# A change to a kernel

A Trainium2 kernel in raw Bass. Each change is traced through the code before it is run; then its result is given, and at the end why.

## The inputs

From the reference program:

~~~python
kernel_name = 'mk_vit_tower_d2_tok_img768_r4_d5325d'
~~~

The reference program's inputs, by name, type and shape:

~~~text
x: float32 [2, 32, 128, 128]
L0_tok_conv_w: float32 [128, 32, 8, 8]
L0_tok_conv_b: float32 [128]
L0_tok_ln1_g: float32 [2, 128]
L0_tok_ln1_b: float32 [2, 128]
L0_tok_qkv_w: float32 [2, 128, 1536]
L0_tok_out_w: float32 [2, 512, 128]
L0_tok_out_b: float32 [2, 128]
L0_tok_ln2_g: float32 [2, 128]
L0_tok_ln2_b: float32 [2, 128]
L0_tok_ff1_w: float32 [2, 128, 512]
L0_tok_ff1_b: float32 [2, 512]
L0_tok_ff2_w: float32 [2, 512, 128]
L0_tok_ff2_b: float32 [2, 128]
L0_tok_lnf_g: float32 [128]
L0_tok_lnf_b: float32 [128]
L0_tok_head_w: float32 [128, 192]
L0_tok_head_b: float32 [192]
L0_attn_w_in: float32 [768, 192]
L0_attn_w_conv: float32 [384, 1, 4]
L0_attn_b_conv: float32 [384]
L0_attn_w_xproj: float32 [44, 384]
L0_attn_w_dt: float32 [384, 12]
L0_attn_b_dt: float32 [384]
L0_attn_A_log: float32 [384, 16]
L0_attn_D_param: float32 [384]
L0_attn_w_out: float32 [192, 384]
L0_attn_w_norm: float32 [192]
L0_ffn_Wg: float32 [128, 192]
L0_ffn_e_bias: float32 [128]
L0_ffn_W_gate_up: float32 [128, 192, 928]
L0_ffn_W_down: float32 [128, 464, 192]
L0_ffn_Wsg: float32 [192, 928]
L0_ffn_Wsu: float32 [192, 928]
L0_ffn_Wsd: float32 [928, 192]
L1_attn_ln_gamma: float32 [192]
L1_attn_ln_beta: float32 [192]
L1_attn_wq: float32 [12, 64, 192]
L1_attn_wk: float32 [12, 64, 192]
L1_attn_xi: float32 [768, 192]
L1_ffn_switch_w: float32 [192, 8]
L1_ffn_switch_b: float32 [8]
L1_ffn_w1: float32 [8, 192, 768]
L1_ffn_b1: float32 [8, 768]
L1_ffn_w2: float32 [8, 768, 192]
L1_ffn_b2: float32 [8, 192]
~~~

## The kernel

This version passes the check below. Parts that the changes do not touch are left out, as marked.

~~~python
from contextlib import ExitStack
import numpy as np
import concourse.bass as bass
from concourse import mybir
from concourse.alu_op_type import AluOpType as ALU
fp32 = mybir.dt.float32
f32r = mybir.dt.float32r
u32 = mybir.dt.uint32
ACT = mybir.ActivationFunctionType
AX = mybir.AxisListType
P = 128
BATCH, SEQ = 2, 256
NT = BATCH * SEQ
T = NT // P
TB = SEQ // P
D = 192
DK, DC = 96, 2
EPS = 1e-5
BANK = 512
class Shared:
    def __init__(self, nc, ctx):
        self.nc = nc
        self.h = ctx.enter_context(nc.sbuf_tensor("h", [P, T, D], fp32))
        self.u = ctx.enter_context(nc.sbuf_tensor("u", [P, T, D], fp32))
        self.uT = ctx.enter_context(nc.sbuf_tensor("uT", [DK, DC, NT], fp32))
        self.ident = ctx.enter_context(nc.sbuf_tensor("ident", [P, P], fp32))
        self.ones = ctx.enter_context(nc.sbuf_tensor("ones", [P, P], fp32))
        self.neghalf = ctx.enter_context(nc.sbuf_tensor("neghalf", [P, T], fp32))
        self.stats = ctx.enter_context(nc.sbuf_tensor("stats", [P, T, 6], fp32))
        self.mv = ctx.enter_context(nc.sbuf_tensor("mv", [P, T, 2], fp32))
        self.var = ctx.enter_context(nc.sbuf_tensor("var", [P, T], fp32))
        self.rstd = ctx.enter_context(nc.sbuf_tensor("rstd", [P, T], fp32))
        self.ps = ctx.enter_context(nc.psum_tensor("ps", [P, 8, BANK], fp32))
        self.stage_semaphores = []
    def stage_semaphore(self, name):
        self.stage_semaphores.append(self.nc.alloc_semaphore(name))
        return self.stage_semaphores[-1]
    def end_stage(self):
        self.nc.clear_and_free_semaphores(self.stage_semaphores)
        self.stage_semaphores = []
        self.nc.all_engine_barrier()
def setup_stage(nc, s):
    consts_set = s.stage_semaphore("consts_set")
    with nc.Block() as block:
        @block.gpsimd
        def _(pool):
            pool.memset(s.ident[:, :], 0.0).then_inc(consts_set, 1)
            pool.memset(s.ones[:, :], 1.0).then_inc(consts_set, 1)
            pool.memset(s.neghalf[:, :], -0.5).then_inc(consts_set, 1)
            pool.wait_ge(consts_set, 3)
            pool.affine_select(out=s.ident[:, :], in_=s.ident[:, :], compare_op=ALU.not_equal,
                               fill=1.0, base=0, pattern=[[-1, P]], channel_multiplier=1)
def ln_vector(dve, s, y, x, n, var_ready, rstd_ready):
# ... lines 54 to 61 left out
    for t in range(T):
        last = dve.tensor_scalar(y[:, t, :], x[:, t, :], s.mv[:, t, 0:1], s.rstd[:, t:t + 1],
                                 ALU.subtract, ALU.mult)
    return last
def ln_pool(pool, s, n, var_ready, rstd_ready):
    pool.wait_ge(var_ready, n + 1)
    pool.tensor_tensor(s.rstd[:, :], s.var[:, :], s.neghalf[:, :], ALU.pow).then_inc(rstd_ready, 1)
def transpose_u(pe, s):
    for c in range(DC):
        for t in range(T):
            last = pe.transpose(s.ps[0:DK, c, t * P:(t + 1) * P], s.u[:, t, c * DK:(c + 1) * DK],
                                s.ident[:, :])
    return last
TD = 128
HEADS, DH = 8, 64
INNER = HEADS * DH
IC = INNER // P
KC = 2048 // P
FM = 512
FC = FM // P
LAYERS = 2
def tok_stage(nc, s, a):
    ctx = ExitStack()
    with ctx:
        def sb(name, shape):
            return ctx.enter_context(nc.sbuf_tensor(name, shape, fp32))
        def sem(name):
            return s.stage_semaphore(name)
# ... lines 90 to 117 left out
        ps = s.ps
# ... lines 119 to 151 left out
        with nc.Block() as block:
            @block.sync
            def _(sp):
                patch_v = a["patches"].rearrange("(k p) t -> p k t", p=P)
                conv_v = a["conv_w"].rearrange("(k p) d -> p k d", p=P)
                for g in range(4):
                    lot = slice(g * KC // 4, (g + 1) * KC // 4)
                    sp.dma_start(conv_w[:, lot, :], conv_v[:, lot, :]).then_inc(patch_in[g], 16)
                    sp.dma_start(patches[:, lot, :], patch_v[:, lot, :]).then_inc(patch_in[g], 16)
                sp.dma_start(conv_b[:, :], a["conv_b"]).then_inc(head_in, 16)
                sp.dma_start(lnf[:, :], a["tok_lnf"]).then_inc(head_in, 16)
# ... lines 163 to 173 left out
            def _(pool):
                pool.memset(ctxT[:, :, :, :], 0.0).then_inc(ctx_zeroed, 1)
                with pool.Fori(0, 2 * LAYERS + 1) as n:
                    ln_pool(pool, s, n, var_ready, rstd_ready)
# ... lines 178 to 190 left out
                def transpose_y(n):
                    pe.wait_ge(y_ready, n + 1)
                    for t in range(T):
                        last = pe.transpose(ps[:, 0, t * P:(t + 1) * P], y[:, t, :], s.ident[:, :])
                    last.then_inc(y_transposed, 1)
                    pe.wait_ge(yT_ready, n + 1)
# ... lines 197 to 266 left out
            def _(dve):
# ... lines 268 to 271 left out
                def normalise(n, gain, shift):
                    ln_vector(dve, s, y, x, n, var_ready, rstd_ready).then_inc(y_ready, 1)
                    dve.wait_ge(y_transposed, n + 1)
                    dve.tensor_scalar(yT[:, :], ps[:, 0, :], gain, shift, ALU.mult, ALU.add).then_inc(yT_ready, 1)
                with dve.Fori(0, LAYERS) as l:
# ... lines 277 to 282 left out
                    for t in range(T):
                        bank = ps[:, (5 + t) % 8, :].rearrange("p (h d) -> p h d", h=HEADS)
                        dve.wait_ge(q_scores, l * T + t + 1)
                        dve.reduce_max(qmax[:, t, :], bank, AX.X)
                        dve.drain()
                        dve.tensor_tensor(q[:, t, :].rearrange("p (h d) -> p h d", h=HEADS), bank,
                                          qmax[:, t, :].unsqueeze(2).broadcast_to((P, HEADS, DH)),
                                          ALU.subtract).then_inc(q_shifted, 1)
                    for t in range(T):
                        head = q[:, t, :].rearrange("p (h d) -> p h d", h=HEADS)
# ... lines 293 to 334 left out
            def _(act):
                with act.Fori(0, LAYERS) as l:
                    for c in range(IC):
                        act.wait_ge(k_max, l * IC + c + 1)
                        for b in range(BATCH):
                            last = act.activation(kT[:, c, b * SEQ:(b + 1) * SEQ], ps[:, 1 + c, b * SEQ:(b + 1) * SEQ],
                                                  ACT.Exp, bias=kneg[:, c, b:b + 1], accum_out=ksum[:, c, b:b + 1])
                        last.then_inc(k_exp, 1)
                    for t in range(T):
                        act.wait_ge(q_shifted, l * T + t + 1)
                        act.activation(q[:, t, :], q[:, t, :], ACT.Exp).then_inc(q_exp, 1)
                    for t in range(T):
                        act.wait_ge(v_product, l * T + t + 1)
                        act.copy(v[:, t, :], ps[:, 1 + t, :]).then_inc(v_ready, 1)
                    for m in range(FC):
                        act.wait_ge(hid_product, l * FC + m + 1)
                        act.activation(hidT[:, m, :], ps[:, 1 + m, :], ACT.Gelu, bias=cols[:, 4 + m:5 + m]).then_inc(hid_ready, 1)
DIN = 2 * D
MC = DIN // P
NS = 16
KW = 4
R = (D + 15) // 16
PAD = KW - 1
def mamba_stage(nc, s, a):
    ctx = ExitStack()
    with ctx:
        def sb(name, shape):
            return ctx.enter_context(nc.sbuf_tensor(name, shape, fp32))
        def sem(name):
            return s.stage_semaphore(name)
# ... lines 365 to 387 left out
        bc_dram = nc.dram_tensor("bc_rows", [2 * NS, NT], fp32).ap()
        ps = s.ps
# ... lines 390 to 416 left out
        with nc.Block() as block:
# ... lines 418 to 435 left out
            def _(pool):
                pool.memset(xp[:, :, :, 0:PAD], 0.0).then_inc(pad_zeroed, 1)
                for n in range(2):
                    ln_pool(pool, s, n, var_ready, rstd_ready)
            @block.tensor
            def _(pe):
# ... lines 442 to 450 left out
                pe.wait_ge(xc_ready, MC)
                for bank, lo, hi in ((0, 0, R), (1, R, R + 2 * NS)):
                    for c in range(MC):
                        last = pe.matmul(ps[0:hi - lo, bank, :], lhsT=w_x[:, c, lo:hi], rhs=xc[:, c, :],
                                         start=(c == 0), stop=(c == MC - 1))
                    last.then_inc(dbc_product, 1)
# ... lines 457 to 549 left out
            def _(act):
                act.wait_ge(weights_in, 7 * 16)
                for c in range(MC):
                    act.wait_ge(conv_done, c + 1)
                    act.activation(xc[:, c, :], xc[:, c, :], ACT.Silu, bias=cols[:, c, KW:KW + 1]).then_inc(xc_ready, 1)
                for c in range(MC):
                    act.wait_ge(x_product, MC + c + 1)
                    act.activation(z[:, c, :], ps[:, 5 + c, :], ACT.Silu).then_inc(xc_ready, 1)
                act.wait_ge(dbc_product, 1)
                act.copy(dt_in[:, :], ps[0:R, 0, :]).then_inc(dbc_ready, 1)
                act.wait_ge(dbc_product, 2)
                act.copy(bc[:, :], ps[0:2 * NS, 1, :]).then_inc(dbc_ready, 1)
                act.activation(a_log[:, :, :], a_log[:, :, :], ACT.Exp).then_inc(a_exp, 1)
                for c in range(MC):
# ... lines 564 to 566 left out
                for c in range(MC):
                    act.activation(soft[:, c, :], soft[:, c, :], ACT.Exp, scale=-1.0)
                act.drain()
                for c in range(MC):
                    act.activation(soft[:, c, :], soft[:, c, :], ACT.Ln, bias=1.0).then_inc(log_ready, 1)
                act.wait_ge(a_ready, 1)
                act.wait_ge(dt_ready, MC)
                with act.Fori(0, NS // 2) as i:
                    for k in range(2):
                        n = i * 2 + k
                        act.wait_ge(decay_free, n + 1)
                        for c in range(MC):
                            act.activation(decay[:, k, c, :], dt[:, c, :], ACT.Exp,
                                           scale=a_log[:, c, bass.ds(n, 1)]).then_inc(decay_ready, 1)
NE = 128
TOP = 6
CAP = 192
SLOTS = 96
GROUPS = NE * CAP // SLOTS
SPARE = GROUPS
NI = 464
IK, IN_ = 116, 4
SI = 8
ROUTED_SCALE = 2.5
FAR = 100000.0
def moe_stage(nc, s, a):
    ctx = ExitStack()
    with ctx:
        def sb(name, shape, dt=fp32):
            return ctx.enter_context(nc.sbuf_tensor(name, shape, dt))
        def sem(name):
            return s.stage_semaphore(name)
# ... lines 599 to 608 left out
        before = sb("moe_before", [P, P])
# ... lines 610 to 641 left out
        tok_dram = nc.dram_tensor("tok_of_slot", [(GROUPS + 1) * SLOTS, 1], fp32).ap()
        u_dram = nc.dram_tensor("u_rows", [NT, D], fp32).ap()
        y_dram = nc.dram_tensor("y_of_slot", [(GROUPS + 1) * SLOTS, D], fp32).ap()
        ps = s.ps
# ... lines 646 to 672 left out
        with nc.Block() as block:
            @block.sync
            def _(sp):
# ... lines 676 to 684 left out
                for n in range(12):
                    lot = (GROUPS + 1) * SLOTS // 12
                    sp.dma_start(y_dram[n * lot:(n + 1) * lot, :].rearrange("r d -> (r d)").rearrange("(p n) -> p n", p=P),
                                 zeros[:, :]).then_inc(y_cleared, 16)
                sp.wait_ge(tok_scattered, TOP * T * 16)
# ... lines 690 to 764 left out
            def _(act):
                act.wait_ge(logits_ready, 1)
                act.activation(sig[:, :, :], ps[:, 2, :].rearrange("p (t e) -> p t e", t=T), ACT.Sigmoid).then_inc(sig_ready, 1)
                for j in range(SI):
                    act.wait_ge(s_product, j + 1)
                    if j >= 2:
                        act.wait_ge(s_ready, j - 1)
                    act.activation(s_act[:, j % 2, :], ps[0:IK, 2 * (j % 2), :], ACT.Silu).then_inc(s_silu, 1)
            @block.vector
            def _(dve):
# ... lines 775 to 823 left out
                dve.drain()
                dve.tensor_tensor(far_f[:, :, :], far_f[:, :, :], picked[:, :, 0, 0:T], ALU.subtract)
                dve.tensor_tensor(read_at[:, :, :], picked[:, :, 2, 0:T], slot_f[:, :, :], ALU.add)
                dve.scalar_tensor_tensor(out=weight[:, :, :], in0=weight[:, :, :], scalar=ROUTED_SCALE, in1=valid[:, :, :],
# ... lines 828 to 875 left out
        with nc.Block() as block:
            @block.sync
            def _(sp):
                with sp.Fori(0, sp.value_load(n_pairs[0:1, 0:1], min_val=1, max_val=GROUPS // 2)) as i:
                    for k in range(2):
                        e = sp.value_load(list_e[0:1, bass.ds(2 * i + k, 1)], min_val=0, max_val=NE - 1)
                        sp.wait_ge(gu_product[k], i + 1)
                        sp.dma_start(w_gu[k][:, :, :], a["moe_w_gu"][bass.ds(e, 1), :, :].rearrange("o (c p) f -> p (o c) f", p=DK)).then_inc(gu_in[k], 16)
                        sp.wait_ge(y_product[k], i + 1)
                        sp.dma_start(w_d[k][:, :, :], a["moe_w_d"][bass.ds(e, 1), :, :].rearrange("o (c p) f -> p (o c) f", p=IK)).then_inc(d_in[k], 16)
            @block.gpsimd
            def _(pool):
                with pool.Fori(0, pool.value_load(n_pairs[0:1, 0:1], min_val=1, max_val=GROUPS // 2)) as i:
                    for k in range(2):
                        g = pool.value_load(list_g[0:1, bass.ds(2 * i + k, 1)], min_val=0, max_val=GROUPS)
                        pool.wait_ge(rows_transposed[k], i + 1)
                        pool.tensor_copy(row_at[k][:, :], tok_at[:, bass.ds(g, 1)]).then_inc(row_at_set[k], 1)
                        pool.wait_ge(row_at_set[k], i + 1)
                        pool.sem_inc(gathers_begun, 1)
                        pool.indirect_dma_start(out=rows[k][:, :], out_offset=None, in_=u_dram,
                                                in_offset=bass.IndirectOffsetOnAxis(ap=row_at[k][:, 0:1], axis=0),
                                                bounds_check=NT - 1, oob_is_err=False).then_inc(rows_in[k], 16)
# ... lines 898 to 930 left out
            def _(act):
# ... lines 932 to 935 left out
                with act.Fori(0, n) as i:
# ... lines 937 to 941 left out
                    for k in range(2):
                        g = act.value_load(list_g[0:1, bass.ds(2 * i + k, 1)], min_val=0, max_val=GROUPS)
                        act.wait_ge(y_stored[k], i * 16 + 16)
                        act.wait_ge(y_product[k], i + 2)
                        act.copy(y[k][:, :], ps[0:SLOTS, 5 + k, 0:D]).then_inc(y_ready[k], 1)
                        act.wait_ge(y_ready[k], i + 2)
                        act.dma_start(y_dram.rearrange("(g c) d -> g c d", c=SLOTS)[bass.ds(g, 1), :, :].rearrange("o c d -> (o c) d"),
                                      y[k][:, :]).then_inc(y_stored[k], 16)
                for k in range(2):
                    act.wait_ge(y_stored[k], n * 16 + 16)
                    act.sem_inc(all_stored, 1)
            @block.vector
            def _(dve):
                for k in range(2):
                    dve.sem_inc(hid_ready[k], 1)
                with dve.Fori(0, dve.value_load(n_pairs[0:1, 0:1], min_val=1, max_val=GROUPS // 2)) as i:
                    for k in range(2):
                        dve.wait_ge(rows_transposed[k], i + 2)
                        dve.tensor_copy(rowsT[k][:, :, :], ps[0:DK, 7 * k, 0:DC * SLOTS].rearrange("p (c n) -> p c n", c=DC)).then_inc(rowsT_ready[k], 1)
                    for k in range(2):
                        dve.wait_ge(silu_ready[k], i + 1)
                        dve.tensor_tensor(hidT[k][:, :, :], act_g[k][:, :, :],
                                          ps[0:IK, 2 + 2 * k, 0:IN_ * SLOTS].rearrange("p (m n) -> p m n", m=IN_), ALU.mult).then_inc(hid_ready[k], 1)
        back = sb("moe_back", [P, TOP, T, D])
        acc = shared
        back_in = [sem(f"moe_back_in{k}") for k in range(TOP)]
        with nc.Block() as block:
            @block.gpsimd
            def _(pool):
                for k in range(TOP):
                    for t in range(T):
                        pool.indirect_dma_start(out=back[:, k, t, :], out_offset=None, in_=y_dram,
                                                in_offset=bass.IndirectOffsetOnAxis(ap=read_at[:, k, t:t + 1], axis=0),
                                                bounds_check=GROUPS * SLOTS - 1, oob_is_err=False).then_inc(back_in[k], 16)
            @block.vector
            def _(dve):
                for k in range(TOP):
                    dve.wait_ge(back_in[k], T * 16)
                    for t in range(T):
                        dve.scalar_tensor_tensor(out=acc[:, t, :], in0=back[:, k, t, :], scalar=weight[:, k, t:t + 1],
                                                 in1=acc[:, t, :], op0=ALU.mult, op1=ALU.add)
                    dve.drain()
                dve.tensor_copy(s.h[:, :, :], acc[:, :, :])
EH, EY = 12, 64
EC = EH * EY // P
EM = 768
DJ = 3
EMC = EM // P
STEPS = 12
ALPHA = 0.1
BETA = 0.125
PAIRS = EC * BATCH
SLOTS_W = PAIRS + 2
OUT_Q, OUT_K = 6, 7
Y_BANKS = (0, 1, 6)
ITEMS_OF = {-1: [("q", 0), ("k", 0), ("q", 1), ("k", 1), ("q_tok", 0), ("mem", 0)]}
for _s in range(SLOTS_W):
    _c = _s // 2
    ITEMS_OF[_s] = [("q_tok", _c + 1), ("k", _c + 2)] if _s % 2 else [("k_tok", _c), ("q", _c + 2)]
    ITEMS_OF[_s] = [_i for _i in ITEMS_OF[_s] if _i[1] < EC]
for _c, _s in ((1, 8), (2, 9), (3, 11), (4, PAIRS), (5, PAIRS)):
    ITEMS_OF[_s].append(("mem", _c))
ITEMS = [_i for _s in range(-1, SLOTS_W) for _i in ITEMS_OF[_s]]
NITEMS = len(ITEMS)
def energy_stage(nc, s, a):
    ctx = ExitStack()
    with ctx:
        def sb(name, shape, dt=fp32):
            return ctx.enter_context(nc.sbuf_tensor(name, shape, dt))
        def sem(name):
            return s.stage_semaphore(name)
        w_s = sb("en_w_s", [P, DJ, 3, EM], f32r)
        g_hi = sb("en_g_hi", [P, DJ, NT], f32r)
        g_lo = sb("en_g_lo", [P, 2, NT], f32r)
        g = sb("en_g", [P, 2, NT])
        wr = sb("en_wr", [P, 3, EMC, D])
        ln = sb("en_ln", [P, DJ, 2])
        x = s.u
        y = sb("en_y", [P, T, 2, D])
        q_c = sb("en_q", [P, 2, NT])
        k_c = sb("en_k", [P, 2, NT])
        q_s = sb("en_q_s", [P, 2, 2, NT], f32r)
        k_hi = sb("en_k_hi", [P, 2, 2, NT], f32r)
        k_lo = sb("en_k_lo", [P, 2, 2, NT], f32r)
        qn = sb("en_qn", [P, 3, T, P])
        kn = sb("en_kn", [P, 3, T, P])
        big = sb("en_big", [P, 3 * EC * NT])
        dqT, dkT, memT = (big[:, i * EC * NT:(i + 1) * EC * NT].rearrange("p (c n) -> p c n", c=EC) for i in range(3))
        wT = big[:, 0:DJ * 3 * EM].rearrange("p (j k e) -> p j k e", j=DJ, k=3)
        neg_max = sb("en_neg_max", [P, 6, TB])
        row_sum = sb("en_row_sum", [P, 6, TB])
        prob = [sb(f"en_prob{i}", [P, TB, SEQ]) for i in range(6)]
        probT = [sb(f"en_probT{i}", [P, TB, SEQ]) for i in range(4)]
        ps = s.ps
        HI = (slice(0, EY), slice(EY, P))
        LO = (slice(EY, P), slice(0, EY))
        weights_in = sem("en_weights_in")
        wr_in = sem("en_wr_in")
        k_lo_zeroed = sem("en_k_lo_zeroed")
        w_split = sem("en_w_split")
        var_ready, rstd_ready = sem("en_var_ready"), sem("en_rstd_ready")
        y_ready = sem("en_y_ready")
        y_transposed = sem("en_y_transposed")
        g_ready = sem("en_g_ready")
        g_hi_ready = sem("en_g_hi_ready")
        g_lo_ready = sem("en_g_lo_ready")
        item = sem("en_item")
        item_out = sem("en_item_out")
        q_hi_ready, k_hi_ready = sem("en_q_hi_ready"), sem("en_k_hi_ready")
        q_split, k_split = sem("en_q_split"), sem("en_k_split")
        scores = sem("en_scores")
        max_ready = sem("en_max_ready")
        exp_ready = sem("en_exp_ready")
        prob_ready = sem("en_prob_ready")
        transposed = sem("en_transposed")
        probT_ready = sem("en_probT_ready")
        pair_done = sem("en_pair_done")
        dq_ready, dk_ready = sem("en_dq_ready"), sem("en_dk_ready")
        grad_product = sem("en_grad_product")
        with nc.Block() as block:
            @block.sync
            def _(sp):
                for j, (lo, hi) in enumerate(((0, P), (EY, D))):
                    sp.dma_start(wT[:, 2 * j, :, :], a["en_wT"].rearrange("k p e -> p k e")[lo:hi, :, :]).then_inc(weights_in, 16)
                    sp.dma_start(ln[:, 2 * j, :], a["en_ln"][lo:hi, :]).then_inc(weights_in, 16)
                for at, (lo, hi) in ((slice(0, EY), (P, D)), (slice(EY, P), (0, EY))):
                    sp.dma_start(wT[at, 1, :, :], a["en_wT"].rearrange("k p e -> p k e")[lo:hi, :, :]).then_inc(weights_in, 16)
                    sp.dma_start(ln[at, 1, :], a["en_ln"][lo:hi, :]).then_inc(weights_in, 16)
                for k in range(3):
                    sp.dma_start(wr[:, k, :, :], a["en_w"][k].rearrange("(c p) d -> p c d", p=P)).then_inc(wr_in, 16)
            @block.gpsimd
            def _(pool):
                for r in range(2):
                    pool.memset(k_lo[LO[r], :, r, :].bitcast(fp32), 0.0).then_inc(k_lo_zeroed, 1)
                    pool.wait_ge(k_lo_zeroed, r + 1)
                def rstd(n):
                    for t in range(T):
                        pool.wait_ge(var_ready, n * T + t + 1)
                        pool.tensor_tensor(s.rstd[:, t:t + 1], s.var[:, t:t + 1], s.neghalf[:, 0:1], ALU.pow).then_inc(rstd_ready, 1)
                        pool.wait_ge(rstd_ready, n * T + t + 1)
                rstd(0)
                rstd(1)
                with pool.Fori(0, STEPS) as n:
                    for c in range(1, EC):
                        pool.wait_ge(q_hi_ready, n * EC + c + 1)
                        for r in range(2):
                            pool.tensor_tensor(q_s[LO[r], c % 2, r, :], q_c[HI[r], c % 2, :],
                                               q_s[HI[r], c % 2, r, :].bitcast(fp32), ALU.subtract).then_inc(q_split, 1)
                            pool.wait_ge(q_split, 2 * EC * n + 2 * c + r + 1)
                        pool.wait_ge(k_hi_ready, n * EC + c + 1)
                        for r in range(2):
                            pool.tensor_tensor(k_lo[HI[r], c % 2, r, :], k_c[HI[r], c % 2, :],
                                               k_hi[HI[r], c % 2, r, :].bitcast(fp32), ALU.subtract).then_inc(k_split, 1)
                            pool.wait_ge(k_split, 2 * EC * n + 2 * c + r + 1)
                    rstd(n + 2)
            @block.tensor
            def _(pe):
                pe.wait_ge(w_split, 1)
                pe.wait_ge(k_lo_zeroed, 2)
                pe.wait_ge(wr_in, 3 * 16)
                with pe.Fori(0, STEPS) as n:
                    for t in range(T):
                        pe.wait_ge(y_ready, n * T + t + 1)
                        for j in range(DJ):
                            last = pe.transpose(ps[:, Y_BANKS[j], t * P:(t + 1) * P],
                                                y[:, t, :, :].rearrange("p k d -> p (k d)")[:, j * P:(j + 1) * P], s.ident[:, :])
                    last.then_inc(y_transposed, 1)
                    pe.wait_ge(g_hi_ready, n * DJ + DJ)
                    pe.wait_ge(g_lo_ready, n + 1)
                    def make(p):
                        kind, c = ITEMS[p]
                        if p >= 2:
                            pe.wait_ge(item_out, n * NITEMS + p - 1)
                        bank = ps[:, p % 2, :]
                        if kind in ("q_tok", "k_tok"):
                            of = ITEMS.index((kind[0], c))
                            if of > p - 2:
                                pe.wait_ge(item_out, n * NITEMS + of + 1)
                            src = (q_c if kind == "q_tok" else k_c)[:, c % 2, :]
                            for t in range(T):
                                last = pe.transpose(bank[:, t * P:(t + 1) * P], src[:, t * P:(t + 1) * P], s.ident[:, :])
                        else:
                            lot = ("q", "k", "mem").index(kind)
                            terms = ((0, g_hi[:, 0, :]), (0, g_lo[:, 0, :]), (1, g_hi[:, 1, :]), (1, g_lo[:, 1, :]), (2, g_hi[:, 2, :]))
                            for i, (j, part) in enumerate(terms):
                                last = pe.matmul(bank, lhsT=w_s[:, j, lot, c * P:(c + 1) * P], rhs=part,
                                                 start=(i == 0), stop=(i == len(terms) - 1))
                        last.then_inc(item, 1)
                    def score(w, r):
                        c, b = w // BATCH, w % BATCH
                        if b == 0 and r == 0:
                            pe.wait_ge(q_split, 2 * EC * n + 2 * c + 2)
                            pe.wait_ge(k_split, 2 * EC * n + 2 * c + 2)
                        if w > 0:
                            pe.wait_ge(exp_ready, n * 2 * PAIRS + 2 * w + r - 1)
                        for i in range(TB):
                            lo = b * SEQ + i * P
                            for part in (k_hi, k_lo):
                                last = pe.matmul(ps[:, 2 + r, i * SEQ:(i + 1) * SEQ], lhsT=q_s[:, c % 2, r, lo:lo + P],
                                                 rhs=part[:, c % 2, r, b * SEQ:(b + 1) * SEQ], start=(part is k_hi), stop=(part is k_lo))
                        last.then_inc(scores, 1)
                    def transpose(w, r):
                        if w > 0:
                            pe.wait_ge(probT_ready, n * 2 * PAIRS + 2 * w + r - 1)
                        pe.wait_ge(prob_ready, n * 2 * PAIRS + 2 * w + r + 1)
                        for i in range(TB):
                            for j in range(TB):
                                last = pe.transpose(ps[:, 4 + r, j * SEQ + i * P:j * SEQ + (i + 1) * P],
                                                    prob[(2 * w + r) % 6][:, i, j * P:(j + 1) * P], s.ident[:, :])
                        last.then_inc(transposed, 1)
                    def combine(w):
                        c, b = w // BATCH, w % BATCH
                        if b == 0:
                            pe.wait_ge(item_out, n * NITEMS + ITEMS.index(("k_tok", c)) + 1)
                            if c >= 1:
                                pe.wait_ge(dq_ready, n * EC + c)
                                pe.wait_ge(dk_ready, n * EC + c)
                        seq = slice(b * SEQ, (b + 1) * SEQ)
                        for i in range(TB):
                            for r in range(2):
                                pe.matmul(ps[HI[r], OUT_K, seq], lhsT=qn[:, c % 3, b * TB + i, HI[r]],
                                          rhs=prob[(2 * w + r) % 6][:, i, :], start=(i == 0), stop=(i == TB - 1))
                        pe.wait_ge(probT_ready, n * 2 * PAIRS + 2 * w + 2)
                        for j in range(TB):
                            for r in range(2):
                                last = pe.matmul(ps[HI[r], OUT_Q, seq], lhsT=kn[:, c % 3, b * TB + j, HI[r]],
                                                 rhs=probT[(2 * w + r) % 4][:, j, :], start=(j == 0), stop=(j == TB - 1))
                        last.then_inc(pair_done, 1)
                    def back(t, lot, src, c, start=False, stop=False):
                        return pe.matmul(ps[:, 2 + t, 0:D], lhsT=src[:, c, t * P:(t + 1) * P], rhs=wr[:, lot, c, :],
                                         start=start, stop=stop)
                    def back_mem(t):
                        if t == 0:
                            pe.wait_ge(item_out, n * NITEMS + NITEMS)
                        if t < 2:
                            pe.wait_ge(exp_ready, n * 2 * PAIRS + 2 * PAIRS - 1 + t)
                        else:
                            pe.wait_ge(probT_ready, n * 2 * PAIRS + 2 * PAIRS - 3 + t)
                        for c in range(EMC):
                            back(t, 2, memT, c, start=(c == 0))
                    p = 0
                    for _ in ITEMS_OF[-1]:
                        make(p)
                        p += 1
                    for slot in range(SLOTS_W):
                        if slot < PAIRS:
                            score(slot, 0)
                            score(slot, 1)
                        for _ in ITEMS_OF[slot][:1]:
                            make(p)
                            p += 1
                        if 1 <= slot <= PAIRS:
                            transpose(slot - 1, 0)
                            transpose(slot - 1, 1)
                        for _ in ITEMS_OF[slot][1:]:
                            make(p)
                            p += 1
                        if slot == PAIRS + 1:
                            back_mem(0)
                        if slot >= 2:
                            combine(slot - 2)
                    for t in range(1, T):
                        back_mem(t)
                    for t in range(T):
                        for c in range(EC):
                            pe.wait_ge(dq_ready, n * EC + c + 1)
                            back(t, 0, dqT, c)
                            pe.wait_ge(dk_ready, n * EC + c + 1)
                            last = back(t, 1, dkT, c, stop=(c == EC - 1))
                        last.then_inc(grad_product, 1)
            @block.scalar
            def _(act):
                act.wait_ge(weights_in, 8 * 16)
                with act.Fori(0, STEPS) as n:
                    act.wait_ge(y_transposed, n + 1)
                    act.activation(g_hi[:, 2, :], ps[:, Y_BANKS[2], :], ACT.Identity, bias=ln[:, 2, 1:2], scale=ln[:, 2, 0:1]).then_inc(g_hi_ready, 1)
                    for j in range(2):
                        act.wait_ge(g_ready, n * 2 + j + 1)
                        act.copy(g_hi[:, j, :], g[:, j, :]).then_inc(g_hi_ready, 1)
                    def take(p):
                        kind, c = ITEMS[p]
                        act.wait_ge(item, n * NITEMS + p + 1)
                        bank = ps[:, p % 2, :]
                        if kind in ("q", "k"):
                            if c >= 2:
                                act.wait_ge(q_split if kind == "q" else k_split, 2 * EC * n + 2 * c - 2)
                            last = act.copy((q_c if kind == "q" else k_c)[:, c % 2, :], bank)
                        elif kind == "mem":
                            last = act.activation(memT[:, c, :], bank, ACT.Relu)
                        else:
                            if c >= 3:
                                act.wait_ge(pair_done, n * PAIRS + BATCH * (c - 2))
                            last = act.copy((qn if kind == "q_tok" else kn)[:, c % 3, :, :], bank.rearrange("p (t n) -> p t n", t=T))
                        last.then_inc(item_out, 1)
                    def exponentiate(w, r):
                        u = (2 * w + r) % 6
                        act.wait_ge(max_ready, n * 2 * PAIRS + 2 * w + r + 1)
                        if w >= 3:
                            act.wait_ge(pair_done, n * PAIRS + w - 2)
                        for i in range(TB):
                            last = act.activation(prob[u][:, i, :], ps[:, 2 + r, i * SEQ:(i + 1) * SEQ], ACT.Exp,
                                                  bias=neg_max[:, u, i:i + 1], accum_out=row_sum[:, u, i:i + 1])
                        last.then_inc(exp_ready, 1)
                    p = 0
                    for _ in ITEMS_OF[-1]:
                        take(p)
                        p += 1
                    for slot in range(SLOTS_W):
                        if slot >= 4 and slot % 2 == 0:
                            c = slot // 2 - 2
                            act.wait_ge(pair_done, n * PAIRS + 2 * c + 2)
                            act.mul(dqT[:, c, :], ps[:, OUT_Q, :], 1.0 / BETA).then_inc(dq_ready, 1)
                        if slot < PAIRS:
                            exponentiate(slot, 0)
                            exponentiate(slot, 1)
                        for _ in ITEMS_OF[slot][:1]:
                            take(p)
                            p += 1
                        if 1 <= slot <= PAIRS:
                            w = slot - 1
                            for r in range(2):
                                act.wait_ge(transposed, n * 2 * PAIRS + 2 * w + r + 1)
                                if w >= 2:
                                    act.wait_ge(pair_done, n * PAIRS + w - 1)
                                act.copy(probT[(2 * w + r) % 4][:, :, :], ps[:, 4 + r, :].rearrange("p (j n) -> p j n", j=TB)).then_inc(probT_ready, 1)
                        for _ in ITEMS_OF[slot][1:]:
                            take(p)
                            p += 1
                    act.wait_ge(pair_done, n * PAIRS + PAIRS)
                    act.mul(dqT[:, EC - 1, :], ps[:, OUT_Q, :], 1.0 / BETA).then_inc(dq_ready, 1)
            @block.vector
            def _(dve):
                def normalised(y, x, t, n):
                    dve.bn_stats(s.stats[:, t, :], x)
                    dve.drain()
                    dve.bn_aggr(s.mv[:, t, :], s.stats[:, t, :])
                    dve.drain()
                    dve.tensor_scalar(s.var[:, t:t + 1], s.mv[:, t, 1:2], EPS, None, ALU.add).then_inc(var_ready, 1)
                    dve.wait_ge(rstd_ready, n * T + t + 1)
                    if len(y.shape) == 3:
                        x = x.unsqueeze(1).broadcast_to((P, 2, D))
                    return dve.tensor_scalar(y, x, s.mv[:, t, 0:1], s.rstd[:, t:t + 1], ALU.subtract, ALU.mult)
                for t in range(T):
                    normalised(x[:, t, :], s.h[:, t, :], t, 0)
                dve.drain()
                for t in range(T):
                    normalised(y[:, t, :, :], x[:, t, :], t, 1).then_inc(y_ready, 1)
                dve.wait_ge(weights_in, 8 * 16)
                dve.tensor_scalar(wT[:, :, 1, :], wT[:, :, 1, :], BETA, None, ALU.mult)
                dve.drain()
                dve.tensor_copy(w_s[:, :, :, :], wT)
                dve.drain()
                dve.tensor_tensor(w_s[EY:P, 1, :, :], wT[EY:P, 1, :, :], w_s[EY:P, 1, :, :].bitcast(fp32), ALU.subtract)
                dve.tensor_tensor(w_s[:, 2, :, :], wT[:, 2, :, :], w_s[:, 2, :, :].bitcast(fp32), ALU.subtract).then_inc(w_split, 1)
                with dve.Fori(0, STEPS) as n:
                    dve.wait_ge(y_transposed, n + 1)
                    for j in range(2):
                        dve.tensor_scalar(g[:, j, :], ps[:, Y_BANKS[j], :], ln[:, j, 0:1], ln[:, j, 1:2], ALU.mult, ALU.add).then_inc(g_ready, 1)
                    for j in range(2):
                        dve.wait_ge(g_hi_ready, n * DJ + 2 + j)
                        last = dve.tensor_tensor(g_lo[:, j, :], g[:, j, :], g_hi[:, j, :].bitcast(fp32), ALU.subtract)
                    last.then_inc(g_lo_ready, 1)
                    def split_q(c):
                        dve.wait_ge(item_out, n * NITEMS + ITEMS.index(("q", c)) + 1)
                        for r in range(2):
                            last = dve.tensor_copy(q_s[HI[r], c % 2, r, :], q_c[HI[r], c % 2, :])
                        last.then_inc(q_hi_ready, 1)
                        if c == 0:
                            dve.drain()
                            for r in range(2):
                                dve.tensor_tensor(q_s[LO[r], 0, r, :], q_c[HI[r], 0, :],
                                                  q_s[HI[r], 0, r, :].bitcast(fp32), ALU.subtract).then_inc(q_split, 1)
                    def split_k(c):
                        dve.wait_ge(item_out, n * NITEMS + ITEMS.index(("k", c)) + 1)
                        for r in range(2):
                            for at in (HI[r], LO[r]):
                                last = dve.tensor_copy(k_hi[at, c % 2, r, :], k_c[HI[r], c % 2, :])
                        last.then_inc(k_hi_ready, 1)
                        if c == 0:
                            dve.drain()
                            for r in range(2):
                                dve.tensor_tensor(k_lo[HI[r], 0, r, :], k_c[HI[r], 0, :],
                                                  k_hi[HI[r], 0, r, :].bitcast(fp32), ALU.subtract).then_inc(k_split, 1)
                    split_q(0)
                    split_k(0)
                    split_q(1)
                    for slot in range(SLOTS_W):
                        w = slot
                        if slot >= 4 and slot % 2 == 0:
                            c = slot // 2 - 2
                            dve.wait_ge(pair_done, n * PAIRS + 2 * c + 2)
                            dve.tensor_copy(dkT[:, c, :], ps[:, OUT_K, :]).then_inc(dk_ready, 1)
                        if slot < PAIRS:
                            for r in range(2):
                                dve.wait_ge(scores, n * 2 * PAIRS + 2 * w + r + 1)
                                dve.tensor_reduce(neg_max[:, (2 * w + r) % 6, :], ps[:, 2 + r, :].rearrange("p (i m) -> p i m", i=TB),
                                                  axis=AX.X, op=ALU.max, negate=True).then_inc(max_ready, 1)
                            c = slot // 2 + 1 + slot % 2
                            if c < EC:
                                (split_k, split_q)[slot % 2](c)
                            for r in range(2):
                                u = (2 * w + r) % 6
                                dve.wait_ge(exp_ready, n * 2 * PAIRS + 2 * w + r + 1)
                                dve.reciprocal(row_sum[:, u, :], row_sum[:, u, :])
                                dve.drain()
                                for i in range(TB):
                                    last = dve.tensor_scalar(prob[u][:, i, :], prob[u][:, i, :], row_sum[:, u, i:i + 1], None, ALU.mult)
                                last.then_inc(prob_ready, 1)
# ... lines 1350 to 1358 left out
SE = 8
SCAP = 5 * NT // (4 * SE)
SF = 768
SM = SF // P
def switch_stage(nc, s, a):
    ctx = ExitStack()
    with ctx:
        def sb(name, shape, dt=fp32):
            return ctx.enter_context(nc.sbuf_tensor(name, shape, dt))
        def sem(name):
            return s.stage_semaphore(name)
# ... lines 1370 to 1396 left out
        ps = s.ps
# ... lines 1398 to 1420 left out
        with nc.Block() as block:
            @block.sync
            def _(sp):
                sp.dma_start(w_switch[:, :, :], a["sw_w_switch"].rearrange("(c p) e -> p c e", p=DK)).then_inc(small_in, 16)
                sp.dma_start(b_switch[:, :], a["sw_b_switch"]).then_inc(small_in, 16)
                with sp.Fori(0, SE // 2) as i:
                    for k in range(2):
                        e = bass.ds(2 * i + k, 1)
                        sp.wait_ge(down_product[k], i + 1)
                        sp.dma_start(w1[k][:, :, :], a["sw_w1"][e, :, :].rearrange("o (c p) f -> p (o c) f", p=DK)).then_inc(w_in[k], 16)
                        sp.dma_start(b1[k][:, :], a["sw_b1"][e, :, :].rearrange("o p m -> p (o m)")).then_inc(w_in[k], 16)
                        sp.dma_start(w2[k][:, :, :], a["sw_w2"][e, :, :].rearrange("o (c p) d -> p (o c) d", p=P)).then_inc(w_in[k], 16)
                        sp.dma_start(b2[k][:, :], a["sw_b2"][e, :]).then_inc(w_in[k], 16)
            @block.gpsimd
            def _(pool):
                pool.iota(iota_j[:, :], [[1, slots]], base=0, channel_multiplier=0, allow_small_or_imprecise_dtypes=True).then_inc(consts, 1)
                pool.iota(tok_id[:, :], [[P, T]], base=0, channel_multiplier=1, allow_small_or_imprecise_dtypes=True).then_inc(consts, 1)
                ln_pool(pool, s, 0, var_ready, rstd_ready)
            @block.tensor
            def _(pe):
# ... lines 1441 to 1452 left out
                pe.wait_ge(routed, 1)
                for bank, src in ((3, p_max), (4, route)):
                    for t in range(T):
                        last = pe.matmul(ps[:, bank, t * P:(t + 1) * P], lhsT=src[:, t:t + 1].broadcast_to((P, P)),
                                         rhs=s.ident[:, :], start=True, stop=True)
                last.then_inc(spread, 1)
# ... lines 1459 to 1497 left out
            def _(act):
# ... lines 1499 to 1502 left out
                for e in range(SE):
                    act.wait_ge(select_transposed, e + 1)
                    act.copy(selectT[:, e, :], ps[0:SCAP, 4 + e % 4, :]).then_inc(selectT_ready, 1)
                with act.Fori(0, SE // 2) as i:
                    for k in range(2):
# ... lines 1508 to 1511 left out
            def _(dve):
# ... lines 1513 to 1521 left out
                dve.drain()
                dve.tensor_tensor(prob[:, :, :], logits, row_max[:, :].unsqueeze(2).broadcast_to((P, T, SE)), ALU.subtract).then_inc(shifted, 1)
                dve.wait_ge(exp_ready, 1)
                dve.reduce_sum(row_max[:, :], prob[:, :, :], AX.X)
# ... lines 1526 to 1585 left out
def laid_out(i):
    g = {k: np.asarray(v) for k, v in i.items()}
    put = {}
    def add(name, a):
        put[name] = np.ascontiguousarray(a)
# ... lines 1591 to 1626 left out
    add("sw_b2", g["L1_ffn_b2"])
    return put
def vit_tower(nc, a):
    with ExitStack() as ctx:
# ... lines 1631 to 1643 left out
        h_stored = s.stage_semaphore("h_stored")
        with nc.Block() as block:
            @block.sync
            def _(sp):
                sp.dma_start(a["out"].rearrange("(t p) d -> p t d", p=P), s.h[:, :, :]).then_inc(h_stored, 16)
                sp.wait_ge(h_stored, 16)
def kernel(**inputs):
    import concourse.bacc as bacc
    from concourse.bass_utils import run_bass_kernel_spmd
    nc = bacc.Bacc("TRN2", target_bir_lowering=False, num_devices=1)
    put = laid_out(inputs)
    a = {name: nc.dram_tensor("in_" + name, v.shape, mybir.dt.from_np(v.dtype), kind="ExternalInput").ap()
         for name, v in put.items()}
    a["out"] = nc.dram_tensor("out_h", (NT, D), fp32, kind="ExternalOutput").ap()
    vit_tower(nc, a)
    r = run_bass_kernel_spmd(nc, [{"in_" + name: v for name, v in put.items()}], core_ids=[0])
    return r.results[0]["out_h"].reshape(BATCH, SEQ, D)
~~~

## The check

Each version is built for the chip and then run in the instruction-level simulator with its race detector on. The run must end, and the outputs must be finite and agree with the reference within bounds. A version can fail by a data race, a semaphore race, a deadlock, NaN or inf, wrong values, a read of memory that it has not written, or a refusal by the build. The simulator fills memory that was never written with NaN and refuses most reads of bytes that still belong to an earlier tile.

## Change 1, to the kernel above

~~~diff
--- before.py
+++ after.py
@@ -993,7 +993,7 @@
 PAIRS = EC * BATCH
 SLOTS_W = PAIRS + 2
 OUT_Q, OUT_K = 6, 7
-Y_BANKS = (0, 1, 6)
+Y_BANKS = (6, 7, 2)
 ITEMS_OF = {-1: [("q", 0), ("k", 0), ("q", 1), ("k", 1), ("q_tok", 0), ("mem", 0)]}
 for _s in range(SLOTS_W):
     _c = _s // 2
@@ -1106,8 +1106,20 @@
                             last = pe.transpose(ps[:, Y_BANKS[j], t * P:(t + 1) * P],
                                                 y[:, t, :, :].rearrange("p k d -> p (k d)")[:, j * P:(j + 1) * P], s.ident[:, :])
                     last.then_inc(y_transposed, 1)
-                    pe.wait_ge(g_hi_ready, n * DJ + DJ)
-                    pe.wait_ge(g_lo_ready, n + 1)
+                    def product(p, terms):
+                        kind, c = ITEMS[p]
+                        for j, part in terms:
+                            if p == 0 and part is g_hi:
+                                pe.wait_ge(g_hi_ready, n * DJ + j + 1)
+                            if p == 0 and part is g_lo and j == 1:
+                                pe.wait_ge(g_lo_ready, n * 2 + 1)
+                            if p == 0 and part is g_lo and j == 0:
+                                pe.wait_ge(g_lo_ready, n * 2 + 2)
+                            last = pe.matmul(ps[:, p % 2, :], lhsT=w_s[:, j, ("q", "k", "mem").index(kind), c * P:(c + 1) * P],
+                                             rhs=part[:, j, :], start=(part is g_hi and j == 0), stop=(part is g_lo and j == 0))
+                        return last
+                    hi_terms = tuple((j, g_hi) for j in range(DJ))
+                    lo_terms = ((1, g_lo), (0, g_lo))
                     def make(p):
                         kind, c = ITEMS[p]
                         if p >= 2:
@@ -1121,11 +1133,7 @@
                             for t in range(T):
                                 last = pe.transpose(bank[:, t * P:(t + 1) * P], src[:, t * P:(t + 1) * P], s.ident[:, :])
                         else:
-                            lot = ("q", "k", "mem").index(kind)
-                            terms = ((0, g_hi[:, 0, :]), (0, g_lo[:, 0, :]), (1, g_hi[:, 1, :]), (1, g_lo[:, 1, :]), (2, g_hi[:, 2, :]))
-                            for i, (j, part) in enumerate(terms):
-                                last = pe.matmul(bank, lhsT=w_s[:, j, lot, c * P:(c + 1) * P], rhs=part,
-                                                 start=(i == 0), stop=(i == len(terms) - 1))
+                            last = product(p, hi_terms + lo_terms)
                         last.then_inc(item, 1)
                     def score(w, r):
                         c, b = w // BATCH, w % BATCH
@@ -1179,8 +1187,13 @@
                             pe.wait_ge(probT_ready, n * 2 * PAIRS + 2 * PAIRS - 3 + t)
                         for c in range(EMC):
                             back(t, 2, memT, c, start=(c == 0))
-                    p = 0
-                    for _ in ITEMS_OF[-1]:
+                    for terms in (hi_terms, lo_terms):
+                        for p in range(2):
+                            last = product(p, terms)
+                            if terms is lo_terms:
+                                last.then_inc(item, 1)
+                    p = 2
+                    for _ in ITEMS_OF[-1][2:]:
                         make(p)
                         p += 1
                     for slot in range(SLOTS_W):
@@ -1214,10 +1227,10 @@
                 act.wait_ge(weights_in, 8 * 16)
                 with act.Fori(0, STEPS) as n:
                     act.wait_ge(y_transposed, n + 1)
-                    act.activation(g_hi[:, 2, :], ps[:, Y_BANKS[2], :], ACT.Identity, bias=ln[:, 2, 1:2], scale=ln[:, 2, 0:1]).then_inc(g_hi_ready, 1)
-                    for j in range(2):
-                        act.wait_ge(g_ready, n * 2 + j + 1)
-                        act.copy(g_hi[:, j, :], g[:, j, :]).then_inc(g_hi_ready, 1)
+                    for j in range(DJ):
+                        if j == 1:
+                            act.wait_ge(g_ready, n + 1)
+                        act.activation(g_hi[:, j, :], ps[:, Y_BANKS[j], :], ACT.Identity, bias=ln[:, j, 1:2], scale=ln[:, j, 0:1]).then_inc(g_hi_ready, 1)
                     def take(p):
                         kind, c = ITEMS[p]
                         act.wait_ge(item, n * NITEMS + p + 1)
@@ -1295,12 +1308,17 @@
                 dve.tensor_tensor(w_s[:, 2, :, :], wT[:, 2, :, :], w_s[:, 2, :, :].bitcast(fp32), ALU.subtract).then_inc(w_split, 1)
                 with dve.Fori(0, STEPS) as n:
                     dve.wait_ge(y_transposed, n + 1)
-                    for j in range(2):
-                        dve.tensor_scalar(g[:, j, :], ps[:, Y_BANKS[j], :], ln[:, j, 0:1], ln[:, j, 1:2], ALU.mult, ALU.add).then_inc(g_ready, 1)
-                    for j in range(2):
-                        dve.wait_ge(g_hi_ready, n * DJ + 2 + j)
-                        last = dve.tensor_tensor(g_lo[:, j, :], g[:, j, :], g_hi[:, j, :].bitcast(fp32), ALU.subtract)
-                    last.then_inc(g_lo_ready, 1)
+                    for j in (1, 0):
+                        if j == 0:
+                            dve.wait_ge(g_hi_ready, n * DJ + 1)
+                        last = dve.tensor_scalar(g[:, j, :], ps[:, Y_BANKS[j], :], ln[:, j, 0:1], ln[:, j, 1:2], ALU.mult, ALU.add)
+                        if j == 1:
+                            last.then_inc(g_ready, 1)
+                    dve.wait_ge(g_hi_ready, n * DJ + 2)
+                    for j in (1, 0):
+                        if j == 0:
+                            dve.drain()
+                        dve.tensor_tensor(g_lo[:, j, :], g[:, j, :], g_hi[:, j, :].bitcast(fp32), ALU.subtract).then_inc(g_lo_ready, 1)
                     def split_q(c):
                         dve.wait_ge(item_out, n * NITEMS + ITEMS.index(("q", c)) + 1)
                         for r in range(2):
~~~

### Trace

1. The hunks in order.
 - `Y_BANKS` goes from (0, 1, 6) to (6, 7, 2): PSUM banks of the y transposes and their readers.
 - PE: two up-front waits go; `product(p, terms)` holds waits on `g_hi_ready` and `g_lo_ready` and writes bank p % 2.
 - PE `make`: the five-term loop becomes `product(p, hi_terms + lo_terms)`.
 - PE: items 0 and 1 are issued as hi terms of both, then lo terms of both; `make` starts at p = 2.
 - ACT: all three `g_hi` chunks come from PSUM, with one `g_ready` wait.
 - DVE: `g` is made in order 1, 0; `g_ready` rises once per step, `g_lo_ready` twice.

2. Bank 6 on entry to a step. Could a transpose of step n+1 overwrite it before ACT has read the last OUT_Q? ACT reads it in `act.mul(dqT[:, EC - 1, :], ps[:, OUT_Q, :], ...).then_inc(dq_ready, 1)`. EC = 6, so this is the sixth increment of the step. PE waits `dq_ready >= 6n + 6` in the back loop at c = 5 before it reaches the next transposes. Ordered.

3. Bank 7 likewise: PE waits `dk_ready >= 6n + 6`. The copies shown for c = 0 to 4 attach that increment to the read of OUT_K. The c = 5 copy is in the omitted lines 1350 to 1358, so its text is not used here; the PE wait is printed and requires the sixth increment.

4. Bank 2 is new for j = 2. Its last writer is `back(0, ...)`, read by DVE for the gradient. The transpose of t = 0 waits `y_ready >= n*T + 1`, and y of token tile 0 depends on that gradient. The update itself is in the omitted lines; nothing printed contradicts the dependence, and the passing order already has y follow the update. Tiles 1 to 3 read banks 3 to 5 on DVE, while PE writes only 6, 7 and 2, so those pairs do not collide. For n = 0, the preceding stage ended with a barrier.

5. Banks 0 and 1: is the WAR edge still there without the transposes and the two waits? ITEMS has 6 each of q, k, q_tok, k_tok and mem, so NITEMS = 30. Items 28 and 29 sit in banks 0 and 1. `back_mem(0)` waits `item_out >= 30n + 30`, meaning that ACT has read both. The next `product(0, hi_terms)` comes later on PE. Closed for trips 1, 6 and 11; trip 0 has no earlier reader in this stage.

6. Readers of the transposed y, step n, all after `y_transposed >= n + 1`. ACT j = 0 reads bank 6 while DVE j = 1 reads bank 7. ACT j = 1 reads bank 7 after `g_ready >= n + 1`, attached to DVE's bank 7 read. DVE j = 0 reads bank 6 after `g_hi_ready >= 3n + 1`, attached to ACT's bank 6 read. ACT j = 2 reads bank 2 alone. The Trainium skill's PSUM page counts even read against read in one bank and quadrant as a collision; no such pair remains here.

7. Could these waits form a cycle? ACT j = 0 needs nothing from DVE, and DVE j = 1 nothing from ACT. Then each has what the other needs. PE's waits come from those chains alone. No cycle exists.

8. Same-engine reads on DVE. `g_lo` j = 1 reads `g[:, 1]`, written two instructions earlier. The wait `g_hi_ready >= 3n + 2` is met by ACT j = 1, which itself waited on `g_ready`, incremented by that write. `g_lo` j = 0 reads `g[:, 0]`, written by an instruction with no increment; `dve.drain()` stands before it. The Trainium skill's VectorE page warns that the implicit flush is not a fence, but here an explicit drain or a semaphore covers each read. The g_hi chunks read are covered by counts 3n + 2 and 3n + 1.

9. PE counts. p = 0 hi: waits 3n + 1, 3n + 2, 3n + 3, matching ACT's order j = 0, 1, 2. p = 0 lo: j = 1 waits 2n + 1, j = 0 waits 2n + 2, matching DVE's order 1, 0. At n = 0: 1, 2, 3 and 1, 2; n = 5: 16, 17, 18 and 11, 12; n = 11: 34, 35, 36 and 23, 24. ACT and DVE cannot run a step ahead, because `y_transposed` gates both. Each semaphore has one incrementing engine. p = 1 and later follow on PE's own queue after the same waits.

10. Accumulation flags. For p = 0: `start` on g_hi j = 0, `stop` on g_lo j = 0, which is last in `lo_terms`. Two groups are open together, p = 0 in bank 0 and p = 1 in bank 1. The Trainium skill's PSUM page gives the cleared zone as the single 2 KiB bank of the output, so neither start clears the other's bits. `item` rises on the lo j = 0 matmul of each: two increments, then `make(2)` onward, 30 in all. ACT's `take(0)` reads bank 0 after the group ends, while PE is in bank 1. `make(2)` waits `item_out >= 30n + 1` before bank 0.

11. Later writes to the y banks. `score(0, 0)` writes bank 2; PE has passed `g_hi_ready >= 3n + 3`, so ACT's read is complete. `combine(0)` writes 6 and 7 at slot 2. ACT's reads are covered by the same wait. DVE's bank 7 read is covered by `g_ready` feeding ACT j = 1. DVE's bank 6 read precedes the drain ahead of the instruction that brings `g_lo_ready` to 2n + 2, which PE awaited. Closed.

12. Overwrites of `g_hi`, `g_lo` and `g` in step n+1. PE's last readers precede the transposes whose completion increments `y_transposed`, and matmuls complete in order. ACT no longer reads `g`; DVE is its only user.

13. Values. ACT computes scale * y + bias with one rounding; DVE multiplies then adds. Could hi and lo then mismatch? `g_lo = g - g_hi` subtracts the actual stored hi, so hi + lo still gives g closely; an fp32-level difference is absorbed. Chunk 2 was already made by this ACT form, with f32r output. The five products are the same pairs: hi with w_s 0, 1, 2 and lo with w_s 0, 1; only the addition order changes.

14. Operands. `part[:, j, :]` is [128, 512]; `g_lo` is indexed only by 0 and 1. `part is g_hi` compares the same Python objects. The bias and scale are [P, 1] slices of `ln`, loaded under `weights_in >= 128`. No new buffer is declared. Nothing suggests a refusal.

15. Weighing: no fault was found. The riskiest new access is the j = 2 transpose into bank 2 after the gradient read, closed by `pe.wait_ge(y_ready, n * T + t + 1)`; next is DVE's bank 6 read, closed by `dve.wait_ge(g_hi_ready, n * DJ + 1)`. The forecast is that the version will pass, with a small remainder for the omitted DVE tail.

Verdict before the run: it passes the check (chance of passing: 93 in 100).

### Result

The version passed the check.

## Why change 1 passed

A near version failed with a data race:

~~~text
PsumBankConflict: PSUM bank conflict (core 0): Activation READ(ps) and the earlier DVE READ(ps) both use PSUM bank 6, partitions 0-31, and nothing orders them: the earlier instruction is DVE instruction #655 and engine Activation is only synchronized with DVE instructions through #653.
[cut]
~~~

From that version to this one:

~~~diff
--- before.py
+++ after.py
@@ -1043,4 +1043,5 @@
         y_ready = sem("en_y_ready")
         y_transposed = sem("en_y_transposed")
+        g_ready = sem("en_g_ready")
         g_hi_ready = sem("en_g_hi_ready")
         g_lo_ready = sem("en_g_lo_ready")
@@ -1228,4 +1229,6 @@
                     act.wait_ge(y_transposed, n + 1)
                     for j in range(DJ):
+                        if j == 1:
+                            act.wait_ge(g_ready, n + 1)
                         act.activation(g_hi[:, j, :], ps[:, Y_BANKS[j], :], ACT.Identity, bias=ln[:, j, 1:2], scale=ln[:, j, 0:1]).then_inc(g_hi_ready, 1)
                     def take(p):
@@ -1307,5 +1310,9 @@
                     dve.wait_ge(y_transposed, n + 1)
                     for j in (1, 0):
-                        dve.tensor_scalar(g[:, j, :], ps[:, Y_BANKS[j], :], ln[:, j, 0:1], ln[:, j, 1:2], ALU.mult, ALU.add)
+                        if j == 0:
+                            dve.wait_ge(g_hi_ready, n * DJ + 1)
+                        last = dve.tensor_scalar(g[:, j, :], ps[:, Y_BANKS[j], :], ln[:, j, 0:1], ln[:, j, 1:2], ALU.mult, ALU.add)
+                        if j == 1:
+                            last.then_inc(g_ready, 1)
                     dve.wait_ge(g_hi_ready, n * DJ + 2)
                     for j in (1, 0):
~~~

The change makes ACT and DVE both read the same transposed y in PSUM. ACT goes j = 0, 1 (banks 6, 7) and DVE goes j = 1, 0 (banks 7, 6). Both start after `y_transposed >= n + 1`.

The opposite order alone orders nothing; two attached increments do. DVE's bank 6 read stands behind `dve.wait_ge(g_hi_ready, n * DJ + 1)`, which ACT's bank 6 read increments. ACT's bank 7 read stands behind `act.wait_ge(g_ready, n + 1)`, which DVE's bank 7 read increments. Neither first read needs the other engine, so no cycle forms.

The near version lacks exactly these waits. Its message names an Activation READ and a DVE READ of `ps` bank 6, with Activation synchronized only through DVE #653 while the read is #655. That is likely ACT's j = 0 `activation` against DVE's j = 0 `tensor_scalar`. The bank 7 pair was also open there; the message as printed does not name it.

The deciding rule comes from the message and from the Trainium skill's PSUM page: two engines may not access one bank and quadrant at once, read against read included. By that page the near version could also fail on a chip (not run).

The trace in hindsight. The forecast was right. Step 6 decided it: it paired the reads of banks 6 and 7, quoted both counts, and applied the read-against-read rule that the near version broke. Step 7 rightly excluded a cycle. Recounted: EC = 6, NITEMS = 30, and waits of 34, 35, 36 and 23, 24 at n = 11.

Step 4 rests on the left-out DVE tail for the order of the gradient read and y, and on an unprinted call for the preceding barrier. Step 3 leaves the sixth `dk_ready` increment to the same tail. The pass settles these doubts for the simulator only. Step 15 put the bank 2 access first and the bank 6 read second; the near run shows that the bank 6 wait is needed.

To carry over, when a change makes a second engine read a PSUM bank and quadrant that another engine already reads, check that a semaphore wait or an all-engine barrier orders one read after the other for each shared bank and quadrant; opposite loop orders are not enough.
